# A change to a kernel

A Trainium2 kernel in raw Bass. Each change is traced through the code before it is run; then its result is given, and at the end why.

## The inputs

From the reference program:

~~~python
kernel_name = 'mk_sandwich_d1_jaxref_r4_17c95f'
~~~

The reference program's inputs, by name, type and shape:

~~~text
L0_attn_hidden_states: float32 [2, 2048, 256]
L0_attn_Wq: float32 [256, 256]
L0_attn_bq: float32 [256]
L0_attn_Wk: float32 [256, 256]
L0_attn_bk: float32 [256]
L0_attn_Wv: float32 [256, 256]
L0_attn_bv: float32 [256]
L0_attn_Wo: float32 [768, 256]
L0_attn_bo: float32 [256]
L0_attn_Wg: float32 [256, 3]
L0_attn_bg: float32 [3]
L0_attn_Wc: float32 [1024, 256]
L0_attn_bc: float32 [256]
L0_attn_Ws: float32 [256, 1]
L0_attn_bs: float32 [1]
L0_ffn_wqkv: float32 [2, 256, 1536]
L0_ffn_q_scale: float32 [2, 64]
L0_ffn_k_scale: float32 [2, 64]
L0_ffn_wo: float32 [2, 512, 256]
L0_ffn_ln_g: float32 [2, 256]
L0_ffn_ln_b: float32 [2, 256]
L0_ffn_w1: float32 [2, 256, 1364]
L0_ffn_b1: float32 [2, 1364]
L0_ffn_w2: float32 [2, 682, 256]
L0_ffn_b2: float32 [2, 256]
~~~

## The kernel

This version passes the check below. Parts that the changes do not touch are left out, as marked.

~~~python
from contextlib import ExitStack
import numpy as np
import concourse.bass as bass
from concourse import mybir
ALU = mybir.AluOpType
ACT = mybir.ActivationFunctionType
F32 = mybir.dt.float32
F32R = mybir.dt.float32r
AX_X = mybir.AxisListType.X
P = 128
B, N, D = 2, 2048, 256
DC = D // P
NB = B * N // P
BPB = N // P
# ... lines 15 to 17 left out
GT = GB * P
RATIO, SEL, WIN = 4, 128, 64
NCOMP = N // RATIO
SCALE = 0.25
WK = WIN + WIN // 2
ROUNDS = SEL // 8
DEPTH, HEADS, DH = 2, 8, 64
INNER = HEADS * DH
QK_SCALE = 8.0
# ... lines 27 to 33 stand in the diff
SHARE = 3 * INNER // (NG // 2)
SPLITS = 4 + NG // 2
def hs_slot(t):
    return t + t // BPB
def build(nc, x0, Wq, bq, Wk, bk, Wv, bv, Wo, bo, Wg, bg, Wc, bc, Ws, bs,
          wqkv, q_scale, k_scale, wo, ln_g, ln_b, w1, b1, w2, b2, rope_base, out):
    with ExitStack() as ctx:
        base = [(nc.sbuf_base + 63) // 64 * 64]
        def place(name, shape, dt=F32):
            size = 4 * int(np.prod(shape[1:]))
            at = base[0]
            base[0] += (size + 31) // 32 * 32
            assert base[0] <= nc.sbuf_top, (name, base[0])
            return nc.alloc_sbuf_tensor_at(name, shape, dt, offset=at)
        def sem(name):
            return ctx.enter_context(nc.semaphore(name))
        x_sb = place("x_sb", [P, NB, D])
        hs_attn = place("hs_attn", [P, NB + B, P])
        hs_ffn = place("hs_ffn", [P, NB + B, P])
        ident = place("ident", [P, P])
        mask_tab = place("mask_tab", [P, 2, P])
        mask_odd = place("mask_odd", [P, 2, P])
        mask_even = place("mask_even", [P, 2, P])
        neg_half = place("neg_half", [P, 16])
        warm = place("warm", [P, 1])
        raw = place("raw", [P, 3, 1536])
        qk_sc = place("qk_sc", [P, 2, DH])
        zero = place("zero", [P, 1])
        stage0_base = base[0]
        rope_at = base[0]
        rope = place("rope", [P, BPB, 2, 2, DH])
        wqkv_at = base[0]
        wqkv_hi = place("wqkv_hi", [P, DC, 3 * INNER], F32R)
        wqkv_lo = place("wqkv_lo", [P, DC, 3 * INNER], F32R)
        wo_sb = place("wo_sb", [P, INNER // P, D])
# ... lines 69 to 72 left out
        sc_x = place("sc_x", [P, 2, 2, DH])
        ln_gb = place("ln_gb", [P, 2, DC])
        b1_sb = place("b1_sb", [P, 2, FC])
        b2_sb = place("b2_sb", [P, D])
        work_base = base[0]
        h_in = place("h_in", [P, DC, P])
        hT_hi = place("hT_hi", [P, DC, P], F32R)
# ... lines 80 to 89 stand in the diff
        neg_max = place("neg_max", [P, HEADS])
        psums = place("psums", [P, HEADS])
        pinv = place("pinv", [P, HEADS])
        pT = place("pT", [P, 2, 4 * P])
        oT = place("oT", [P, INNER // P, P])
# ... lines 95 to 165 left out
        c_max = place("c_max", [P, 4])
        sel_m = place("sel_m", [P, 2, P])
        cT = place("cT", [P, DC, B * NCOMP + B * P])
        bank = ctx.enter_context(nc.psum_tensor("bank", [P, 8, 512], F32))
        x1_dram = nc.dram_tensor("x1_scratch", [NB, P, D], F32, kind="Internal").ap()
# ... lines 171 to 176 stand in the diff
            eng.drain().then_inc(phase_done, 1)
        def await_phase(eng, n):
            eng.wait_ge(phase_done, 5 * n)
            settle(eng)
        def end_phase(eng, n):
# ... lines 182 to 262 left out
        kv_zero = sem("kv_zero")
        h_staged = sem("h_staged")
        mask_set = sem("mask_set")
        hT_ps = sem("hT_ps")
        hT_hi_ready = sem("hT_hi_ready")
        hT_lo_ready = sem("hT_lo_ready")
        qk_raw = [sem("q_raw"), sem("k_raw")]
        v_raw = sem("v_raw")
        squares = [sem("squares_q"), sem("squares_k")]
        rotated = [sem("rotated_q"), sem("rotated_k")]
        ss_ready = [sem("ss_ready_q"), sem("ss_ready_k")]
        ss_floor = [sem("ss_floor_q"), sem("ss_floor_k")]
        r_ready = [sem("r_ready_q"), sem("r_ready_k")]
        z_ready = [sem("z_ready_q"), sem("z_ready_k")]
# ... lines 277 to 291 stand in the diff
        ot_ready = sem("ot_ready")
        wo_ps = sem("wo_ps")
        x_attn = sem("x_attn")
        hs_ffn_moved = sem("hs_ffn_moved")
# ... lines 296 to 452 left out
        def _(pool):
# ... lines 454 to 502 left out
            def double_norm_scale(b):
# ... lines 504 to 516 left out
                pool.tensor_scalar(m_t[:, 4:5], m_t[:, 3:4], 1e-5, 4.0, ALU.add, ALU.mult).then_inc(m_step, 1)
                pool.wait_ge(m_step, 7 * b + 6)
                pool.tensor_tensor(m_t[:, 5:6], m_t[:, 4:5], neg_half[:, 0:1], ALU.pow).then_inc(m_step, 1)
                pool.wait_ge(m_step, 7 * b + 7)
                pool.tensor_tensor(m_scale[:], m_t[:, 5:6], m_t[:, 0:1], ALU.mult).then_inc(m_scaled, 1)
# ... lines 522 to 525 left out
            with pool.Fori(0, NB - 2) as b:
# ... lines 527 to 532 left out
            for lay in range(DEPTH):
                pool.wait_ge(small_loaded, 64 * (lay + 1))
                settle(pool)
                pool.tensor_scalar(sc_x[:, 0, 0], qk_sc[:, 0], -QK_SCALE, None, ALU.mult).then_inc(sc_made, 1)
                pool.tensor_copy(sc_x[:, 0, 1], qk_sc[:, 1]).then_inc(sc_made, 1)
                for i, s in ((0, QK_SCALE), (1, -1.0)):
                    pool.tensor_scalar(sc_x[:, 1, i, 0:32], qk_sc[:, i, 32:64], s, None, ALU.mult).then_inc(sc_made, 1)
                    pool.tensor_scalar(sc_x[:, 1, i, 32:64], qk_sc[:, i, 0:32], -s, None, ALU.mult).then_inc(sc_made, 1)
                pool.wait_ge(sc_made, 18 + 6 * (lay + 1))
                sn = pT[:].rearrange("p a (t k d) -> p (a t) k d", k=2, d=32)
                for i, h in ((0, 0), (0, 1), (1, 0)):
# ... lines 544 to 581 stand in the diff
                        pool.wait_ge(nT_full, 2 * n + c + 1)
                        pool.wait_ge(nT_hi, 2 * n + c + 1)
                        settle(pool)
                        pool.tensor_tensor(h_lo[:, half, c], h_full[:, c], h_hi[:, half, c], ALU.subtract).then_inc(nT_lo, 1)
                n0 = lay * (NG + 1)
                pool.wait_ge(split_hi, SPLITS * lay + DC + 2)
                settle(pool)
                pool.tensor_tensor(w1_lo[:, 1], raw[:, 1, 0:2 * HID], w1_hi[:, 1], ALU.subtract)
# ... lines 590 to 594 left out
                def last_sum(g, i, load):
                    pool.wait_ge(f_norm, (g + 1) * GB)
                    pool.wait_ge(f_x1_loaded[i], 16 * load)
                    settle(pool)
                    pool.tensor_tensor(f_y[:, i], f_y[:, i], f_x1[:, i], ALU.add).then_inc(f_sum, 1)
                def group(u, i, before):
# ... lines 601 to 604 left out
                    pool.tensor_tensor(x_sb[:, bass.ds(g * GB, GB), :], x_sb[:, bass.ds(g * GB, GB), :],
                                       b2_sb[:, None, :].broadcast_to([P, GB, D]), ALU.add).then_inc(b2_added, 1)
# ... lines 607 to 633 left out
        def _(act):
# ... lines 635 to 692 left out
            def win_exp(j):
                act.wait_ge(win_m, j + 1)
                act.activation(pw[:], pw[:], ACT.Exp, bias=w_max[:, 0:1], scale=-1.0,
# ... lines 696 to 701 left out
            with act.Fori(0, NB) as j:
                act.wait_ge(win_pt_ps, j + 1)
                act.activation(pTw[0:WK, :], bank[0:WK, 4, 0:P], ACT.Copy).then_inc(win_pt, 1)
                act.wait_ge(win_c_ps, j + 1)
                act.activation(cTw[:], bank[:, 5, 0:2 * P].rearrange("p (m q) -> p m q", m=DC), ACT.Copy).then_inc(win_c, 1)
                win_exp(j + 1)
                win_front(j + 2)
                win_qk(j + 2)
            end_phase(act, 3)
            act.wait_ge(raw_attn, 16)
            for c in range(DC):
# ... lines 713 to 779 stand in the diff
                for c in range(DC):
                    act.activation(w1_hi[:, c], raw[:, c, 0:2 * HID], ACT.Copy).then_inc(split_hi, 1)
                raw_w2 = raw[:, 2, :].rearrange("p (c n) -> p c n", n=D)
                act.activation(w2_hi[0:FW, 0:FC - 1], raw_w2[0:FW, 0:FC - 1], ACT.Copy).then_inc(split_hi, 1)
                act.activation(w2_hi[0:fw(FC - 1), FC - 1], raw_w2[0:fw(FC - 1), FC - 1], ACT.Copy).then_inc(split_hi, 1)
                await_phase(act, 5 + 4 * lay)
                def norm_hi(n, half):
                    for c in range(DC):
                        act.wait_ge(nT_ps, 1 + n + 1)
                        act.activation(h_hi[:, half, c], bank[:, 6 + c], ACT.Identity, bias=ln_gb[:, 1, c:c + 1],
                                       scale=ln_gb[:, 0, c:c + 1]).then_inc(nT_hi, 1)
# ... lines 791 to 794 left out
                with act.Fori(0, NG // 2) as u:
# ... lines 796 to 813 left out
        def _(pe):
# ... lines 815 to 927 left out
            def win_scores(j):
                pe.wait_ge(win_q, 4 * j + 4)
                pe.wait_ge(win_k, 2 * j + 2)
                for m in range(DC):
                    mm = pe.matmul(bank[:, 3, 0:WK], qTw[:, m].rearrange("p a b -> p (a b)"), kTw[:, m], start=(m == 0), stop=(m == DC - 1))
                mm.then_inc(win_s, 1)
# ... lines 934 to 938 left out
            with pe.Fori(0, NB) as j:
                pe.wait_ge(win_p, j + 1)
                pe.transpose(bank[0:WK, 4, 0:P], pw[:], ident[:]).then_inc(win_pt_ps, 1)
                win_values(j + 1, 0)
                pe.wait_ge(win_pt, j + 1)
                for m in range(DC):
                    mm = pe.matmul(bank[:, 5, m * P:(m + 1) * P], vw[0:WK, m * P:(m + 1) * P], pTw[0:WK, :], start=True, stop=True)
                mm.then_inc(win_c_ps, 1)
# ... lines 947 to 950 left out
                pe.wait_ge(win_add, 1 + j)
                for m in range(DC):
                    mm = pe.matmul(bank[:, 6, 0:D], cTw[:, m], wo3_sb[:, 2 * DC + m], start=(m == 0), stop=(m == DC - 1))
                mm.then_inc(win_o, 1)
# ... lines 955 to 1059 stand in the diff
                    for c in range(DC):
                        for i in range(GB):
                            tr = pe.transpose(bank[:, 6 + c, i * P:(i + 1) * P], hn[:, i, c * P:(c + 1) * P], ident[:])
                    tr.then_inc(nT_ps, 1)
                def up(k, j, half):
# ... lines 1065 to 1067 left out
                    for to, first, done in ((0, HID, g_ps), (2, 0, a_ps)):
                        if to == 2 and j >= 2:
                            pe.wait_ge(act_ready, FC * k + j - 1)
                        cols = slice(first + j * FW, first + j * FW + w)
                        for c in range(DC):
                            pe.matmul(bank[0:w, to + j % 2], w1_hi[:, c, cols], h_hi[:, half, c], start=(c == 0), stop=False)
                            pe.matmul(bank[0:w, to + j % 2], w1_lo[:, c, cols], h_hi[:, half, c], start=False, stop=False)
                            mm = pe.matmul(bank[0:w, to + j % 2], w1_hi[:, c, cols], h_lo[:, half, c], start=False, stop=(c == DC - 1))
                        mm.then_inc(done, 1)
# ... lines 1077 to 1106 left out
        def _(dve):
# ... lines 1108 to 1293 left out
            for c in range(DC):
                dve.wait_ge(split_hi, c + 1)
                dve.tensor_tensor(wqkv_lo[:, c], raw[:, c], wqkv_hi[:, c], ALU.subtract)
            for lay in range(DEPTH):
                dve.wait_ge(sc_made, 18 + 6 * (lay + 1))
                cs = raw[:, 2, 0:BPB * 64].rearrange("p (t k d) -> p t k d", t=BPB, k=2)
                for i in range(2):
                    for h in range(2):
                        dve.tensor_tensor(rope[:, :, 0, i, 32 * h:32 * h + 32], cs[:, :, i, :],
                                          sc_x[:, 0, i, 32 * h:32 * h + 32][:, None, :].broadcast_to([P, BPB, 32]), ALU.mult)
                sn = pT[:].rearrange("p a (t k d) -> p (a t) k d", k=2, d=32)
# ... lines 1305 to 1408 stand in the diff
                        t = g * GB + b
                        dve.bn_stats(bst[:, b, 0], x_sb[:, t, 0:P]).then_inc(n_stats, 1)
                        dve.bn_stats(bst[:, b, 1], hs_ffn[:, t + t // BPB, :]).then_inc(n_stats, 1)
                    dve.wait_ge(n_stats, 2 * GB * (n + 1))
                    settle(dve)
                    for b in range(GB):
                        dve.bn_aggr(mv[:, b], bst[:, b].rearrange("p a s -> p (a s)")).then_inc(n_aggr, 1)
                def norm_apply(n, g):
                    dve.wait_ge(n_rs, n + 1)
                    dve.wait_ge(nT_ps, 1 + n)
                    settle(dve)
                    for b in range(GB):
                        t = g * GB + b
                        for c, src in enumerate((x_sb[:, t, 0:P], hs_ffn[:, t + t // BPB, :])):
                            dve.tensor_scalar(hn[:, b, c * P:(c + 1) * P], src, mv[:, b, 0:1], rstd[:, b:b + 1],
                                              ALU.subtract, ALU.mult).then_inc(n_norm, 1)
                def norm_full(n):
                    dve.wait_ge(nT_lo, 1 + 2 * n)
                    for c in range(DC):
                        dve.wait_ge(nT_hi, 2 * n + c + 1)
                        dve.tensor_scalar(h_full[:, c], bank[:, 6 + c], ln_gb[:, 0, c:c + 1], ln_gb[:, 1, c:c + 1], ALU.mult, ALU.add).then_inc(nT_full, 1)
# ... lines 1430 to 1513 left out
    half = np.arange(0, DH, 2, dtype=np.float32)
# ... lines 1515 to 1518 left out
    scale = base[None, :] ** (((t - N // 2) / 64.0).astype(np.float64))[:, None]
# ... lines 1520 to 1537 left out
~~~

## The check

Each version is built for the chip and then run in the instruction-level simulator with its race detector on. The run must end, and the outputs must be finite and agree with the reference within bounds. A version can fail by a data race, a semaphore race, a deadlock, NaN or inf, wrong values, a read of memory that it has not written, or a refusal by the build. The simulator fills memory that was never written with NaN and refuses most reads of bytes that still belong to an earlier tile.

## Change 1, to the kernel above

~~~diff
--- before.py
+++ after.py
@@ -27,7 +27,7 @@
 HID = 682
 FC = 6
 FW = 114
-BIG = 1e30
+BIG = 1e25
 MARK = -3.4e38
 def fw(j):
     return min(FW, HID - j * FW)
@@ -80,10 +80,10 @@
         hT_lo = place("hT_lo", [P, DC, P], F32R)
         qk_cos = place("qk_cos", [P, 2, INNER])
         qk_sin = place("qk_sin", [P, 2, INNER])
-        qk_sq = qk_sin
+        qk_sq = place("qk_sq", [P, 2, INNER])
         sumsq = place("sumsq", [P, 2 * HEADS])
-        rnorm = place("rnorm", [P, 2 * HEADS])
-        qT = place("qT", [P, HEADS // 2, 2, P])
+        rnorm = place("rnorm", [P, 3 * HEADS])
+        qT = place("qT", [P, HEADS // 2, P])
         kT = place("kT", [P, HEADS // 2, 2, P])
         v_sb = place("v_sb", [P, 2, INNER])
         prob = place("prob", [P, HEADS, 2, P])
@@ -171,6 +171,18 @@
         consts_ready = sem("consts_ready")
         phase_done = sem("phase_done")
         waited = sem("waited")
+        HIDDEN = (2, 3, 1, 0, 5, 4, 7, 6)
+        EXPED = (2, 3, 0, 1, 4, 7, 5, 6)
+        INVERTED = (1, 0, 2, 3)
+        P_DVE = (2, 0, 4, 6)
+        P_ACT = (3, 1, 5, 7)
+        TURNED = (1, 0, 3, 2)
+        def nth(order, k, x):
+            return len(order) * k + order.index(x) + 1
+        def live(n, lag):
+            return type(n) is not int or 0 <= n - lag < NB
+        def follows(b, n):
+            return type(b) is not int or b >= n
         def settle(eng):
             eng.sem_inc(waited, 1)
         def arrive(eng):
@@ -277,15 +289,14 @@
         qk_ready = [sem("q_ready"), sem("k_ready")]
         qkT_ps = [sem("qT_ps"), sem("kT_ps")]
         kT_ready = sem("kT_ready")
-        q_even = sem("q_even")
-        q_odd = sem("q_odd")
+        qT_ready = sem("qT_ready")
         v_ready = sem("v_ready")
-        s_ready = sem("s_ready")
+        s_ready = [sem("s_ready_a"), sem("s_ready_b")]
         masked = sem("masked")
         exped = sem("exped")
         inverted = sem("inverted")
-        p_even = sem("p_even")
-        p_odd = sem("p_odd")
+        p_dve = sem("p_dve")
+        p_act = sem("p_act")
         pt_ps = sem("pt_ps")
         pt_ready = sem("pt_ready")
         pv_done = sem("pv_done")
@@ -544,38 +555,45 @@
                     pool.tensor_tensor(rope[:, :, 1, i, 32 * h:32 * h + 32], sn[:, :, i, :],
                                        sc_x[:, 1, i, 32 * h:32 * h + 32][:, None, :].broadcast_to([P, BPB, 32]), ALU.mult)
                 end_phase(pool, 4 + 4 * lay)
-                def stage_h(t):
-                    pool.tensor_copy(h_in[:, 0], x_sb[:, t, 0:P]).then_inc(h_staged, 1)
-                    pool.tensor_copy(h_in[:, 1], hs_attn[:, t + t // BPB, :]).then_inc(h_staged, 1)
-                def front(f):
-                    for which in range(2):
-                        part = slice(which * HEADS, (which + 1) * HEADS)
-                        pool.wait_ge(ss_floor[which], f + 1)
+                k0 = lay * NB
+                def stage_h(b):
+                    if follows(b, 1):
+                        pool.wait_ge(hT_ps, k0 + b)
                         settle(pool)
-                        pool.tensor_tensor(rnorm[:, part], sumsq[:, part], neg_half[:, part], ALU.pow).then_inc(r_ready[which], 1)
-                        if which == 0:
-                            pool.wait_ge(rotated[0], 2 * f + 2)
-                            pool.tensor_tensor(qk_cos[:, 0], qk_cos[:, 0], qk_sin[:, 0], ALU.add).then_inc(z_ready[0], 1)
-                f0 = lay * (NB + 1)
-                stage_h(0)
+                    pool.tensor_copy(h_in[:, 0], x_sb[:, b, 0:P]).then_inc(h_staged, 1)
+                    pool.tensor_copy(h_in[:, 1], hs_attn[:, b + b // BPB, :]).then_inc(h_staged, 1)
+                def root(b, which, part):
+                    pool.wait_ge(ss_floor[which], k0 + b + 1)
+                    settle(pool)
+                    pool.tensor_tensor(rnorm[:, part * HEADS:(part + 1) * HEADS], sumsq[:, which * HEADS:(which + 1) * HEADS],
+                                       neg_half[:, 0:HEADS], ALU.pow).then_inc(r_ready[which], 1)
+                def add_up(b, which):
+                    pool.wait_ge(rotated[which], 2 * (k0 + b) + 2)
+                    settle(pool)
+                    pool.tensor_tensor(qk_cos[:, which], qk_cos[:, which], qk_sin[:, which], ALU.add).then_inc(z_ready[which], 1)
+                def next_mask(b):
+                    pool.wait_ge(masked, nth(HIDDEN, k0 + b, 6))
+                    settle(pool)
+                    pool.tensor_copy(mask_even[:, 1], mask_tab[:, ((b // 2 + 1) % (BPB // 2) + (BPB // 2 - 1)) // (BPB // 2)]).then_inc(mask_set, 1)
+                def step(n, i):
+                    if live(n, 2):
+                        root(n - 2, 1, 2)
+                        add_up(n - 2, 1)
+                        add_up(n - 2, 0)
+                    if live(n, 0):
+                        stage_h(n)
+                    if i == 1 and live(n, 3) and live(n, 1):
+                        next_mask(n - 3)
+                    if live(n, 2):
+                        root(n - 2, 0, i)
                 pool.tensor_copy(mask_even[:, 1], mask_tab[:, 0]).then_inc(mask_set, 1)
-                front(f0)
-                for t in (1, 2):
-                    pool.wait_ge(hT_ps, f0 + lay + t)
-                    settle(pool)
-                    stage_h(t)
-                with pool.Fori(0, NB // 2) as u:
+                for n in range(4):
+                    step(n, n % 2)
+                with pool.Fori(2, NB // 2) as u:
                     for i in range(2):
-                        t = u * 2 + i
-                        front(f0 + t + 1)
-                        if i == 0:
-                            pool.wait_ge(masked, (lay * NB + t + 1) * HEADS + 2 * lay)
-                            settle(pool)
-                            pool.tensor_copy(mask_even[:, 1], mask_tab[:, ((u + 1) % (BPB // 2) + (BPB // 2 - 1)) // (BPB // 2)]).then_inc(mask_set, 1)
-                        pool.wait_ge(hT_ps, f0 + lay + t + 3)
-                        pool.wait_ge(x_attn, 1 + lay * NB + t)
-                        settle(pool)
-                        stage_h((t + 3) % NB)
+                        step(u * 2 + i, i)
+                for n in range(NB, NB + 4):
+                    step(n, n % 2)
                 end_phase(pool, 5 + 4 * lay)
                 def norm_lo(n, half):
                     for c in range(DC):
@@ -713,67 +731,90 @@
                 act.activation(wqkv_hi[:, c], raw[:, c], ACT.Copy).then_inc(split_hi, 1)
             for lay in range(DEPTH):
                 act.wait_ge(x_made, NB)
-                act.activation(qT[:], zero[:, 0:1, None, None].broadcast_to([P, HEADS // 2, 2, P]), ACT.Copy).then_inc(kv_zero, 1)
                 act.activation(kT[:, :, 1], zero[:, 0:1, None].broadcast_to([P, HEADS // 2, P]), ACT.Copy).then_inc(kv_zero, 1)
                 act.activation(v_sb[:, 1], zero[:].broadcast_to([P, INNER]), ACT.Copy).then_inc(kv_zero, 1)
                 end_phase(act, 4 + 4 * lay)
-                def hi(g):
-                    act.wait_ge(hT_ps, g + 1)
-                    act.activation(hT_hi[:], bank[:, 5, 0:2 * P].rearrange("p (c t) -> p c t", c=DC), ACT.Copy).then_inc(hT_hi_ready, 1)
-                def square(f, which):
-                    act.wait_ge(qk_raw[which], f + 1)
+                k0 = lay * NB
+                def hi(b):
+                    act.wait_ge(hT_ps, k0 + b + 1)
+                    act.activation(hT_hi[:], bank[:, 3, 0:2 * P].rearrange("p (c t) -> p c t", c=DC), ACT.Copy).then_inc(hT_hi_ready, 1)
+                def square(b, which):
+                    act.wait_ge(qk_raw[which], k0 + b + 1)
+                    if follows(b, 1):
+                        act.wait_ge(ss_ready[which], k0 + b)
                     act.activation(qk_sq[:, which], bank[:, which], ACT.Square).then_inc(squares[which], 1)
-                def q_out(f):
-                    act.wait_ge(qkT_ps[0], f + 1)
-                    act.activation(qT[DH:P, :, 1, :], bank[DH:P, 0].rearrange("p (c t) -> p c t", t=P), ACT.Copy).then_inc(q_odd, 1)
-                def v_out(f, half):
-                    act.wait_ge(v_raw, f + 1)
+                def q_out(b):
+                    act.wait_ge(qkT_ps[0], k0 + b + 1)
+                    act.activation(qT[:], bank[:, 0].rearrange("p (c t) -> p c t", t=P), ACT.Copy).then_inc(qT_ready, 1)
+                def k_out(b, half):
+                    act.wait_ge(qkT_ps[1], k0 + b + 1)
+                    act.activation(kT[:, :, half], bank[:, 1].rearrange("p (c t) -> p c t", t=P), ACT.Copy).then_inc(kT_ready, 1)
+                def v_out(b, half):
+                    act.wait_ge(v_raw, k0 + b + 1)
+                    if follows(b, 1):
+                        act.wait_ge(pv_done, nth(TURNED, k0 + b - 1, 2))
                     act.activation(v_sb[:, half], bank[:, 2], ACT.Copy).then_inc(v_ready, 1)
-                def exponent(k, h):
-                    act.wait_ge(masked, HEADS * k + 2 * lay + h + 1)
+                def exponent(b, h):
+                    act.wait_ge(masked, nth(HIDDEN, k0 + b, h))
                     act.activation(prob[:, h], prob[:, h], ACT.Exp, bias=neg_max[:, h:h + 1], scale=-1.0,
                                    accum_out=psums[:, h:h + 1]).then_inc(exped, 1)
-                def weigh_odd(k, h):
-                    act.wait_ge(inverted, HEADS * k + h + 1)
-                    act.activation(prob[:, h], prob[:, h], ACT.Copy, scale=pinv[:, h:h + 1]).then_inc(p_odd, 1)
-                def probs_out(k, j):
-                    act.wait_ge(pt_ps, 4 * k + j + 1)
+                def weigh(b, h):
+                    act.wait_ge(inverted, nth(INVERTED, k0 + b, h // 2))
+                    act.activation(prob[:, h], prob[:, h], ACT.Copy, scale=pinv[:, h:h + 1]).then_inc(p_act, 1)
+                def probs_out(b, j):
+                    act.wait_ge(pt_ps, nth(TURNED, k0 + b, j))
                     if j >= 2:
-                        act.wait_ge(pv_done, 4 * k + j - 1)
-                    act.activation(pT[:, j % 2], bank[:, 5 + j % 2], ACT.Copy).then_inc(pt_ready, 1)
-                f0 = lay * (NB + 1)
-                hi(f0 + lay)
-                square(f0, 0)
-                square(f0, 1)
-                v_out(f0, 0)
-                hi(f0 + lay + 1)
-                act.wait_ge(kv_zero, 3 * lay + 3)
-                q_out(f0)
-                with act.Fori(0, NB // 2) as u:
+                        act.wait_ge(pv_done, nth(TURNED, k0 + b, j - 2))
+                    elif follows(b, 1):
+                        act.wait_ge(pv_done, nth(TURNED, k0 + b - 1, j + 2))
+                    act.activation(pT[:, j % 2], bank[:, 6 - j % 2], ACT.Copy).then_inc(pt_ready, 1)
+                def values_out(b):
+                    act.wait_ge(pv_done, nth(TURNED, k0 + b, 2))
+                    if follows(b, 1):
+                        act.wait_ge(wo_ps, k0 + b)
+                    act.activation(oT[:], bank[:, 7].rearrange("p (c t) -> p c t", t=P), ACT.Copy).then_inc(ot_ready, 1)
+                def step(n, i):
+                    if live(n, 2):
+                        exponent(n - 2, 3)
+                    if live(n, 3):
+                        probs_out(n - 3, 3)
+                        probs_out(n - 3, 2)
+                    if live(n, 2):
+                        exponent(n - 2, 0)
+                        exponent(n - 2, 1)
+                        weigh(n - 2, 3)
+                        v_out(n - 2, i)
+                        exponent(n - 2, 4)
+                        exponent(n - 2, 7)
+                        exponent(n - 2, 5)
+                        exponent(n - 2, 6)
+                    if live(n, 0):
+                        hi(n)
+                    if live(n, 2):
+                        weigh(n - 2, 1)
+                    if live(n, 1):
+                        k_out(n - 1, 1 - i)
+                        q_out(n - 1)
+                    if live(n, 0):
+                        square(n, 1)
+                    if live(n, 2):
+                        weigh(n - 2, 5)
+                        probs_out(n - 2, 1)
+                        weigh(n - 2, 7)
+                        probs_out(n - 2, 0)
+                    if live(n, 3):
+                        values_out(n - 3)
+                    if live(n, 0):
+                        square(n, 0)
+                    if live(n, 1):
+                        exponent(n - 1, 2)
+                for n in range(4):
+                    step(n, n % 2)
+                with act.Fori(2, NB // 2) as u:
                     for i in range(2):
-                        k = lay * NB + u * 2 + i
-                        f = f0 + u * 2 + i + 1
-                        for h in range(4):
-                            exponent(k, h)
-                        square(f, 0)
-                        weigh_odd(k, 1)
-                        exponent(k, 4)
-                        exponent(k, 5)
-                        square(f, 1)
-                        weigh_odd(k, 3)
-                        probs_out(k, 0)
-                        probs_out(k, 1)
-                        exponent(k, 6)
-                        exponent(k, 7)
-                        weigh_odd(k, 5)
-                        weigh_odd(k, 7)
-                        probs_out(k, 2)
-                        probs_out(k, 3)
-                        hi(f + lay + 1)
-                        act.wait_ge(pv_done, 4 * k + 4)
-                        act.activation(oT[:], bank[:, 7].rearrange("p (c t) -> p c t", t=P), ACT.Copy).then_inc(ot_ready, 1)
-                        q_out(f)
-                        v_out(f, 1 - i)
+                        step(u * 2 + i, i)
+                for n in range(NB, NB + 4):
+                    step(n, n % 2)
                 arrive(act)
                 act.activation(warm[:], warm[:], ACT.Gelu).then_inc(gate_exp, 1)
                 act.wait_ge(raw_ffn, 48 * (lay + 1))
@@ -955,105 +996,116 @@
             end_phase(pe, 3)
             for lay in range(DEPTH):
                 end_phase(pe, 4 + 4 * lay)
-                def transposes(g):
-                    pe.wait_ge(h_staged, 2 * (g + lay) + 2)
+                k0 = lay * NB
+                def transposes(b):
+                    pe.wait_ge(h_staged, 2 * (k0 + b) + 2)
+                    if follows(b, 2):
+                        pe.wait_ge(masked, nth(HIDDEN, k0 + b - 2, 6))
                     for c in range(DC):
-                        tr = pe.transpose(bank[:, 5, c * P:(c + 1) * P], h_in[:, c], ident[:])
+                        tr = pe.transpose(bank[:, 3, c * P:(c + 1) * P], h_in[:, c], ident[:])
                     tr.then_inc(hT_ps, 1)
-                def project(f, s):
-                    to, c = divmod(s, 2)
-                    if s == 0:
-                        pe.wait_ge(hT_hi_ready, f + lay + 1)
-                        pe.wait_ge(hT_lo_ready, f + lay + 1)
-                    if s == 4:
-                        pe.wait_ge(v_ready, 1 + f)
+                def project(b, to, free, done):
+                    if to == 1:
+                        pe.wait_ge(hT_hi_ready, k0 + b + 1)
+                        pe.wait_ge(hT_lo_ready, k0 + b + 1)
+                    if follows(b, 1):
+                        pe.wait_ge(free, k0 + b + (1 if to == 2 else 0))
                     cols = slice(to * INNER, (to + 1) * INNER)
-                    pe.matmul(bank[:, to], hT_hi[:, c], wqkv_hi[:, c, cols], start=(c == 0), stop=False)
-                    pe.matmul(bank[:, to], hT_hi[:, c], wqkv_lo[:, c, cols], start=False, stop=False)
-                    mm = pe.matmul(bank[:, to], hT_lo[:, c], wqkv_hi[:, c, cols], start=False, stop=(c == 1))
-                    if s in (1, 3):
-                        mm.then_inc(qk_raw[to], 1)
-                    if s == 5:
-                        mm.then_inc(v_raw, 1)
-                def turn_qk(f, which):
-                    pe.wait_ge(qk_ready[which], f + 1)
+                    for c in range(DC):
+                        pe.matmul(bank[:, to], hT_hi[:, c], wqkv_hi[:, c, cols], start=(c == 0), stop=False)
+                        pe.matmul(bank[:, to], hT_hi[:, c], wqkv_lo[:, c, cols], start=False, stop=False)
+                        mm = pe.matmul(bank[:, to], hT_lo[:, c], wqkv_hi[:, c, cols], start=False, stop=(c == DC - 1))
+                    mm.then_inc(done, 1)
+                def turn_qk(b, which):
+                    pe.wait_ge((z_ready[0], qk_ready[1])[which], k0 + b + 1)
                     for c in range(HEADS // 2):
                         tr = pe.transpose(bank[:, which, c * P:(c + 1) * P], qk_cos[:, which, c * P:(c + 1) * P], ident[:])
                     tr.then_inc(qkT_ps[which], 1)
-                def scores(k, j):
+                def scores(b, part):
+                    if part == 0:
+                        pe.wait_ge(kT_ready, k0 + b + 1)
+                        pe.wait_ge(qT_ready, k0 + b + 1)
+                        if follows(b, 1):
+                            pe.wait_ge(masked, nth(HIDDEN, k0 + b - 1, 6))
+                    else:
+                        pe.wait_ge(masked, nth(HIDDEN, k0 + b, 0))
+                    for j in (2 * part, 2 * part + 1):
+                        for e in range(2):
+                            rows64 = slice(e * DH, (e + 1) * DH)
+                            mm = pe.matmul(bank[:, 3 + e, (j % 2) * 2 * P:(j % 2 + 1) * 2 * P], qT[rows64, j],
+                                           kT[rows64, j].rearrange("p a b -> p (a b)"), start=True, stop=True)
+                    mm.then_inc(s_ready[part], 1)
+                def project_out(b, more):
+                    pe.wait_ge(ot_ready, k0 + b + 1)
+                    pe.wait_ge(pt_ready, nth(TURNED, k0 + b + (1 if more else 0), 3))
+                    for c in range(INNER // P):
+                        mm = pe.matmul(bank[:, 5, 0:D], oT[:, c], wo_sb[:, c], start=(c == 0), stop=(c == INNER // P - 1))
+                    mm.then_inc(wo_ps, 1)
+                def turn_probs(b, j):
+                    if j == 1 and follows(b, 2):
+                        pe.wait_ge(x_attn, k0 + b)
+                    if j == 0 and follows(b, 1):
+                        pe.wait_ge(pt_ready, nth(TURNED, k0 + b - 1, 2))
                     if j >= 2:
-                        pe.wait_ge(masked, HEADS * k + 2 * lay + 2 * j - 2)
-                    for e in range(2):
-                        mm = pe.matmul(bank[:, 3 + j % 2, e * 2 * P:(e + 1) * 2 * P], qT[:, j, e],
-                                       kT[:, j].rearrange("p a b -> p (a b)"), start=True, stop=True)
-                    mm.then_inc(s_ready, 1)
-                def project_out(k, c):
-                    mm = pe.matmul(bank[:, 6, 0:D], oT[:, c], wo_sb[:, c], start=(c == 0), stop=(c == INNER // P - 1))
-                    if c == INNER // P - 1:
-                        mm.then_inc(wo_ps, 1)
-                def turn_probs(k, j):
+                        pe.wait_ge(pt_ready, nth(TURNED, k0 + b, j - 2))
+                    for h in (2 * j, 2 * j + 1):
+                        if h % 2 == 0:
+                            pe.wait_ge(p_dve, nth(P_DVE, k0 + b, h))
+                        else:
+                            pe.wait_ge(p_act, nth(P_ACT, k0 + b, h))
+                        for c in range(2):
+                            tr = pe.transpose(bank[:, 6 - j % 2, ((h % 2) * 2 + c) * P:((h % 2) * 2 + c + 1) * P], prob[:, h, c], ident[:])
+                    tr.then_inc(pt_ps, 1)
+                def values(b, j):
                     if j == 1:
-                        pe.wait_ge(x_attn, 1 + k)
-                    if j >= 2:
-                        pe.wait_ge(pt_ready, 4 * k + j - 1)
-                    for h in (2 * j, 2 * j + 1):
-                        pe.wait_ge((p_even, p_odd)[h % 2], HEADS // 2 * k + j + 1)
-                        for c in range(2):
-                            tr = pe.transpose(bank[:, 5 + j % 2, ((h % 2) * 2 + c) * P:((h % 2) * 2 + c + 1) * P], prob[:, h, c], ident[:])
-                    tr.then_inc(pt_ps, 1)
-                def values(k, j):
-                    pe.wait_ge(pt_ready, 4 * k + j + 1)
+                        pe.wait_ge(v_ready, 1 + k0 + b + 1)
+                        if follows(b, 1):
+                            pe.wait_ge(ot_ready, k0 + b)
+                    pe.wait_ge(pt_ready, nth(TURNED, k0 + b, j))
                     for c in range(2):
                         for e in range(2):
                             h = 2 * j + e
                             mm = pe.matmul(bank[e * DH:(e + 1) * DH, 7, j * P:(j + 1) * P], v_sb[:, c, h * DH:(h + 1) * DH],
                                            pT[:, j % 2, (e * 2 + c) * P:(e * 2 + c + 1) * P], start=(c == 0), stop=(c == 1))
                     mm.then_inc(pv_done, 1)
-                f0 = lay * (NB + 1)
-                transposes(f0 + lay)
-                for s in range(6):
-                    project(f0, s)
-                transposes(f0 + lay + 1)
-                turn_qk(f0, 0)
-                turn_qk(f0, 1)
-                pe.wait_ge(kT_ready, f0 + 1)
-                pe.wait_ge(q_even, f0 + 1)
-                pe.wait_ge(q_odd, f0 + 1)
+                def step(n):
+                    if live(n, 3):
+                        values(n - 3, 2)
+                    if live(n, 4):
+                        project_out(n - 4, live(n, 3))
+                    if live(n, 1):
+                        project(n - 1, 2, v_ready, v_raw)
+                    if live(n, 0):
+                        transposes(n)
+                    if live(n, 1):
+                        turn_qk(n - 1, 1)
+                        turn_qk(n - 1, 0)
+                    if live(n, 2):
+                        turn_probs(n - 2, 1)
+                        turn_probs(n - 2, 0)
+                    if live(n, 0):
+                        project(n, 1, kT_ready, qk_raw[1])
+                    if live(n, 1):
+                        scores(n - 1, 0)
+                    if live(n, 0):
+                        project(n, 0, qT_ready, qk_raw[0])
+                    if live(n, 2):
+                        turn_probs(n - 2, 3)
+                        turn_probs(n - 2, 2)
+                        values(n - 2, 1)
+                        values(n - 2, 0)
+                    if live(n, 1):
+                        scores(n - 1, 1)
+                    if live(n, 2):
+                        values(n - 2, 3)
                 pe.wait_ge(wo_loaded, 16 * 8 * (lay + 1))
-                scores(lay * NB, 0)
-                with pe.Fori(0, NB // 2) as u:
+                for n in range(4):
+                    step(n)
+                with pe.Fori(2, NB // 2) as u:
                     for i in range(2):
-                        k = lay * NB + u * 2 + i
-                        f = f0 + u * 2 + i + 1
-                        scores(k, 1)
-                        project(f, 0)
-                        project(f, 1)
-                        scores(k, 2)
-                        project(f, 2)
-                        project(f, 3)
-                        scores(k, 3)
-                        turn_probs(k, 0)
-                        turn_probs(k, 1)
-                        values(k, 0)
-                        project(f, 4)
-                        values(k, 1)
-                        turn_probs(k, 2)
-                        turn_probs(k, 3)
-                        project(f, 5)
-                        values(k, 2)
-                        transposes(f + lay + 1)
-                        values(k, 3)
-                        turn_qk(f, 0)
-                        turn_qk(f, 1)
-                        pe.wait_ge(ot_ready, k + 1)
-                        project_out(k, 0)
-                        project_out(k, 1)
-                        project_out(k, 2)
-                        pe.wait_ge(kT_ready, f + 1)
-                        pe.wait_ge(q_even, f + 1)
-                        pe.wait_ge(q_odd, f + 1)
-                        scores(k + 1, 0)
-                        project_out(k, 3)
+                        step(u * 2 + i)
+                for n in range(NB, NB + 5):
+                    step(n)
                 end_phase(pe, 5 + 4 * lay)
                 def turn_norm(n):
                     pe.wait_ge(n_norm, 8 * (n + 1))
@@ -1305,104 +1357,104 @@
                 dve.tensor_tensor(rope[:, :, 1, 1, 32:64], sn[:, :, 1, :],
                                   sc_x[:, 1, 1, 32:64][:, None, :].broadcast_to([P, BPB, 32]), ALU.mult)
                 end_phase(dve, 4 + 4 * lay)
-                def lo(g):
-                    dve.wait_ge(hT_hi_ready, g + 1)
-                    dve.tensor_tensor(hT_lo[:], bank[:, 5, 0:2 * P].rearrange("p (c t) -> p c t", c=DC), hT_hi[:], ALU.subtract).then_inc(hT_lo_ready, 1)
-                def cosines(f, t, which):
-                    dve.wait_ge(squares[which], f + 1)
+                k0 = lay * NB
+                def lo(b):
+                    dve.wait_ge(hT_hi_ready, k0 + b + 1)
+                    dve.tensor_tensor(hT_lo[:], bank[:, 3, 0:2 * P].rearrange("p (c t) -> p c t", c=DC), hT_hi[:], ALU.subtract).then_inc(hT_lo_ready, 1)
+                def cosines(b, which):
+                    dve.wait_ge(squares[which], k0 + b + 1)
                     dve.tensor_tensor(qk_cos[:, which].rearrange("p (h d) -> p h d", d=DH), bank[:, which].rearrange("p (h d) -> p h d", d=DH),
-                                      rope[:, t % BPB, 0, which][:, None, :].broadcast_to([P, HEADS, DH]), ALU.mult).then_inc(rotated[which], 1)
-                def sines(t, which):
+                                      rope[:, b % BPB, 0, which][:, None, :].broadcast_to([P, HEADS, DH]), ALU.mult).then_inc(rotated[which], 1)
+                def sines(b, which):
+                    dve.wait_ge(squares[which], k0 + b + 1)
                     dve.tensor_tensor(qk_sin[:, which].rearrange("p (h a d) -> p h a d", a=2, d=DH // 2),
                                       bank[:, which].rearrange("p (h a d) -> p h a d", a=2, d=DH // 2)[:, :, ::-1, :],
-                                      rope[:, t % BPB, 1, which].rearrange("p (a d) -> p a d", a=2)[:, None, :, :].broadcast_to([P, HEADS, 2, DH // 2]),
+                                      rope[:, b % BPB, 1, which].rearrange("p (a d) -> p a d", a=2)[:, None, :, :].broadcast_to([P, HEADS, 2, DH // 2]),
                                       ALU.mult).then_inc(rotated[which], 1)
-                def sums(f, which):
-                    dve.wait_ge(squares[which], f + 1)
-                    dve.tensor_reduce(sumsq[:, which * HEADS:(which + 1) * HEADS], qk_sq[:, which].rearrange("p (h d) -> p h d", d=DH),
+                def sums(b, which):
+                    part = slice(which * HEADS, (which + 1) * HEADS)
+                    dve.wait_ge(squares[which], k0 + b + 1)
+                    dve.tensor_reduce(sumsq[:, part], qk_sq[:, which].rearrange("p (h d) -> p h d", d=DH),
                                       AX_X, ALU.add).then_inc(ss_ready[which], 1)
-                def floor_sums(f, which):
-                    part = slice(which * HEADS, (which + 1) * HEADS)
-                    dve.wait_ge(ss_ready[which], f + 1)
+                    dve.wait_ge(ss_ready[which], k0 + b + 1)
                     settle(dve)
                     dve.tensor_scalar(sumsq[:, part], sumsq[:, part], 1e-24, None, ALU.max).then_inc(ss_floor[which], 1)
-                def add_k(f):
-                    dve.wait_ge(rotated[1], 2 * f + 2)
-                    dve.tensor_tensor(qk_cos[:, 1], qk_cos[:, 1], qk_sin[:, 1], ALU.add).then_inc(z_ready[1], 1)
-                def normalise(f, which):
-                    dve.wait_ge(r_ready[which], f + 1)
-                    dve.wait_ge(z_ready[which], f + 1)
-                    z = qk_cos[:, which].rearrange("p (h d) -> p h d", d=DH)
-                    dve.tensor_tensor(z, z, rnorm[:, which * HEADS:(which + 1) * HEADS, None].broadcast_to([P, HEADS, DH]), ALU.mult).then_inc(qk_ready[which], 1)
-                def k_out(f, half):
-                    dve.wait_ge(qkT_ps[1], f + 1)
-                    dve.tensor_copy(kT[:, :, half], bank[:, 1].rearrange("p (c t) -> p c t", t=P)).then_inc(kT_ready, 1)
-                def q_even_out(f):
-                    dve.wait_ge(qkT_ps[0], f + 1)
-                    dve.tensor_copy(qT[0:DH, :, 0], bank[0:DH, 0].rearrange("p (c t) -> p c t", t=P)).then_inc(q_even, 1)
-                f0 = lay * (NB + 1)
-                def hide(i, k, h):
-                    mask = (mask_even, mask_odd)[i]
-                    dve.wait_ge(s_ready, 4 * k + lay + h // 2 + 1)
+                def normalise_k(b):
+                    dve.wait_ge(r_ready[1], k0 + b + 1)
+                    dve.wait_ge(z_ready[1], k0 + b + 1)
+                    z = qk_cos[:, 1].rearrange("p (h d) -> p h d", d=DH)
+                    dve.tensor_tensor(z, z, rnorm[:, 2 * HEADS:3 * HEADS, None].broadcast_to([P, HEADS, DH]), ALU.mult).then_inc(qk_ready[1], 1)
+                def hide(b, h, odd):
+                    mask = (mask_even, mask_odd)[odd]
+                    if h == 2:
+                        dve.wait_ge(r_ready[0], k0 + b + 1)
+                        if not odd:
+                            dve.wait_ge(mask_set, lay * (NB // 2) + b // 2 + 1)
+                    if h in (2, 5):
+                        dve.wait_ge(s_ready[h // 4], k0 + b + 1)
+                        settle(dve)
+                    dve.tensor_tensor_reduce(prob[:, h].rearrange("p a b -> p (a b)"),
+                                             bank[:, 3 + h % 2, (h // 2 % 2) * 2 * P:(h // 2 % 2 + 1) * 2 * P],
+                                             mask[:].rearrange("p a b -> p (a b)"), rnorm[:, odd * HEADS + h:odd * HEADS + h + 1], 3e38, ALU.add, ALU.min,
+                                             neg_max[:, h:h + 1]).then_inc(masked, 1)
+                def inverses(b, p, last):
+                    dve.wait_ge(exped, nth(EXPED, k0 + b, last))
+                    dve.reciprocal(pinv[:, 2 * p:2 * p + 2], psums[:, 2 * p:2 * p + 2]).then_inc(inverted, 1)
+                    dve.wait_ge(inverted, nth(INVERTED, k0 + b, p))
                     settle(dve)
-                    dve.tensor_tensor_reduce(prob[:, h].rearrange("p a b -> p (a b)"), bank[:, 3 + (h // 2) % 2, (h % 2) * 2 * P:(h % 2 + 1) * 2 * P],
-                                             mask[:].rearrange("p a b -> p (a b)"), 1.0, 3e38, ALU.add, ALU.min, neg_max[:, h:h + 1]).then_inc(masked, 1)
-                lo(f0 + lay)
-                for which in range(2):
-                    sums(f0, which)
-                    floor_sums(f0, which)
-                    cosines(f0, 0, which)
-                    sines(0, which)
-                lo(f0 + lay + 1)
-                add_k(f0)
-                normalise(f0, 0)
-                normalise(f0, 1)
-                q_even_out(f0)
-                k_out(f0, 0)
-                dve.wait_ge(mask_set, lay * (NB // 2 + 1) + 1)
-                hide(0, lay * NB, 0)
-                hide(0, lay * NB, 1)
-                with dve.Fori(0, NB // 2) as u:
-                    for i in range(2):
-                        t = u * 2 + i
-                        k = lay * NB + t
-                        f = f0 + t + 1
-                        def weigh(h):
-                            for e in range(2):
-                                dve.wait_ge(exped, HEADS * k + h + e + 1)
-                                dve.reciprocal(pinv[:, h + e:h + e + 1], psums[:, h + e:h + e + 1]).then_inc(inverted, 1)
-                            dve.wait_ge(inverted, HEADS * k + h + 1)
-                            dve.tensor_scalar(prob[:, h], prob[:, h], pinv[:, h:h + 1], None, ALU.mult).then_inc(p_even, 1)
-                        hide(i, k, 2)
-                        hide(i, k, 3)
+                def weigh(h):
+                    dve.tensor_scalar(prob[:, h], prob[:, h], pinv[:, h:h + 1], None, ALU.mult).then_inc(p_dve, 1)
+                def add_rows(b):
+                    dve.wait_ge(wo_ps, k0 + b + 1)
+                    dve.tensor_tensor(x_sb[:, b, :], bank[:, 5, 0:D], x_sb[:, b, :], ALU.add).then_inc(x_attn, 1)
+                def step(n, i):
+                    if live(n, 2):
+                        hide(n - 2, 7, i)
+                    if live(n, 1):
+                        cosines(n - 1, 0)
+                    if live(n, 2):
+                        hide(n - 2, 6, i)
+                    if live(n, 1):
+                        normalise_k(n - 1)
+                    if live(n, 2):
+                        inverses(n - 2, 0, 1)
+                        weigh(2)
                         weigh(0)
-                        weigh(2)
-                        hide(i, k, 4)
-                        hide(i, k, 5)
-                        sums(f, 0)
-                        cosines(f, t + 1, 0)
-                        floor_sums(f, 0)
-                        hide(i, k, 6)
-                        hide(i, k, 7)
-                        sines(t + 1, 0)
-                        sums(f, 1)
+                    if live(n, 4):
+                        add_rows(n - 4)
+                    if live(n, 0):
+                        lo(n)
+                    if live(n, 1):
+                        sums(n - 1, 0)
+                    if live(n, 2):
+                        inverses(n - 2, 2, 5)
+                        inverses(n - 2, 3, 6)
                         weigh(4)
                         weigh(6)
-                        floor_sums(f, 1)
-                        cosines(f, t + 1, 1)
-                        sines(t + 1, 1)
-                        add_k(f)
-                        normalise(f, 0)
-                        normalise(f, 1)
-                        q_even_out(f)
-                        k_out(f, 1 - i)
-                        lo(f + lay + 1)
-                        if i == 1:
-                            dve.wait_ge(mask_set, lay * (NB // 2 + 1) + u + 2)
-                        hide(1 - i, k + 1, 0)
-                        hide(1 - i, k + 1, 1)
-                        dve.wait_ge(wo_ps, k + 1)
-                        dve.tensor_tensor(x_sb[:, t, :], bank[:, 6, 0:D], x_sb[:, t, :], ALU.add).then_inc(x_attn, 1)
+                    if live(n, 0):
+                        sums(n, 1)
+                    if live(n, 1):
+                        hide(n - 1, 2, 1 - i)
+                        hide(n - 1, 3, 1 - i)
+                        hide(n - 1, 1, 1 - i)
+                    if live(n, 0):
+                        sines(n, 1)
+                    if live(n, 1):
+                        hide(n - 1, 0, 1 - i)
+                    if live(n, 0):
+                        sines(n, 0)
+                        cosines(n, 1)
+                    if live(n, 1):
+                        inverses(n - 1, 1, 3)
+                        hide(n - 1, 5, 1 - i)
+                        hide(n - 1, 4, 1 - i)
+                for n in range(4):
+                    step(n, n % 2)
+                with dve.Fori(2, NB // 2) as u:
+                    for i in range(2):
+                        step(u * 2 + i, i)
+                for n in range(NB, NB + 5):
+                    step(n, n % 2)
                 end_phase(dve, 5 + 4 * lay)
                 def norm_stats(n, g):
                     for b in range(GB):
~~~

### Trace

1. Hunks in order.
 - `BIG` goes from 1e30 to 1e25.
 - `qk_sq` gets its own [P,2,512] buffer, `rnorm` grows to 24 columns, and `qT` halves to [P,4,P].
 - Order tuples and the helpers `nth`, `live`, `follows` appear.
 - Semaphores: `q_even`/`q_odd` become `qT_ready`, `s_ready` splits in two, `p_even`/`p_odd` become `p_dve`/`p_act`.
 - Pool, act, pe and dve attention loops are rewritten as `step(n)` pipelines: 4 peeled steps, a Fori from 2 to 16, and 4 or 5 tail steps. hT moves to bank 3, probability transposes to banks 6 and 5, the output projection to bank 5.

2. Space. `qk_sq` adds 4096 bytes per partition, `rnorm` adds 32, `qT` drops from 4096 to 2048. Net growth is about 2080 bytes. The total cannot be formed, since places are left out, and `place` asserts on it. Growth is small.

3. Trips. NB=32. `Fori(2, 16)` gives u=2..15, so n=4..31. Peeled n=0..3, tail n=32..35 (36 on pe and dve). In the loop n is not an int, so `live` and `follows` are true, and at n=4 b=n-4=0. There `project_out(0, True)` and `add_rows(0)` belong. `follows` in the loop: `turn_probs(n-2)` has b≥2, `values_out(n-3)` has b≥1. All hold. In the tail at n=35, `live(35,4)` is b=31, `live(35,3)` is b=32, false; so `project_out(31, False)` runs at n=35, and n=36 has nothing live. At n=34 `project_out(30, True)` waits for TURNED 3 of b=31.

4. `nth` counts. HIDDEN is (2,3,1,0,5,4,7,6). The dve issues for batch b=n-1: 2,3,1,0,5,4 in step n, then 7,6 in step n+1. That matches, with no other hide between. EXPED (2,3,0,1,4,7,5,6): act does `exponent(n-1, 2)` at the end of the step, then 3,0,1,4,7,5,6. Matches. INVERTED (1,0,2,3): `inverses(n-1,1,3)`, then 0, 2, 3. P_DVE (2,0,4,6) and P_ACT (3,1,5,7) match. TURNED (1,0,3,2): pe turns 1,0,3,2; probs_out runs 1,0 then 3,2 next step; values run 1,0,3, then 2 next step. All match.

5. Can the four engines lock? Steady step n, with k0 omitted.
 - pe: values(n-3,2); project_out(n-4); project v(n-1); transposes(n); turn k,q(n-1); turn_probs 1,0(n-2); project k(n); scores a(n-1); project q(n); turn_probs 3,2; values 1,0; scores b(n-1); values 3.
 - values(n-3,2) needs act `probs_out(n-3,2)`, which needs pv_done for `values(n-3,0)`: earlier step. `probs_out(n-3,3)` needs pv for j=1: earlier.
 - act first does `exponent(n-2,3)`, needing hide 3 of the previous dve step. Fine.
 - project_out(n-4) needs `ot_ready` n-3, done by values_out(n-4) in act step n-1, which needs values(n-4,2), in pe step n-1. Fine.
 - project v(n-1) waits `v_ready` ≥ b+1, meaning v_out(n-2): v_out(b) raises to b+1 if kv_zero is separate, so b=n-1 waits n, while v_out(n-2) gives only n-1. The extra one must come from elsewhere: `values` also waits `1+k0+b+1`, and the old code waited `1 + f` in a like place, so an unseen prior increment of one is plausible (the old s==4 wait at f=0 demanded 1 before any v_out). The offset of one is thus in passing code: with it v_out(n-2) gives n. Layer 1 keeps the offset only if each layer adds 32; old layers added 33, with f0 = 33·lay, and new k0 = 32·lay. Consistent.

6. project v(n-1) therefore needs act v_out(n-2), same step, which needs exponents 0,1, `weigh(n-2,3)` and pv_done for `values(n-3,2)`: first on pe. weigh 3 needs inverses(n-2,1), end of dve step n-1, which needs exponent 3, at act's step-n start. Exponents 0,1 need hides from dve step n-1. `exponent 4` needs hide 4, end of dve step n-1; `exponent 7,5,6` need hide 7,6, first in dve step n. hide 7 and 6 need scores b(n-2), pe step n-1. Closes.

7. transposes(n) waits hide 6 of n-2, dve step n, before normalise. It needs h_staged: pool's `stage_h(n)` after root(n-2,1,2), add_up(n-2,1), add_up(n-2,0) under the lag written. But pe's turn_qk(n-1) in step n needs z_ready[0] for b=n-1 and qk_ready[1] for n-1. Pool at its step n adds up n-2, then stages n. Pool at step n+1 adds up n-1, then stages n+1. Pe step n: transposes(n) needs stage_h(n), then turn_qk(n-1) needs pool step n+1's first ops, root(n-1,1) and add_up(n-1,1/0). Those need sums(n-1,1), dve step n-1, and cosines(n-1,0), dve step n. No cycle: pool step n's last op `root(n-2,0,i)` needs ss_floor[0] for n-2, given by sums(n-2,0) in dve step n-1. `next_mask(n-3)` needs hide 6 of n-3, dve step n-1. Fine.

8. Tail of the pool: last b=31 is root/add_up at n=33, live. First: n=0 stages 0; n=1 stages 1 after hT_ps 1; n=2 does root(0,1). Fine.

9. dve step n: cosines(n-1,0) needs squares q(n-1), act step n-1. normalise_k(n-1) needs pool step n+1. inverses(n-2,0,1) needs exponent 1. weigh 2, 0. add_rows(n-4) needs wo_ps: early pe. lo(n) needs hi(n), act after exponent 6. sums(n-1,0). inverses 5 and 6 need exponents. sums(n,1) needs square(n,1) on act, after weigh(n-2,1), k_out(n-1), q_out(n-1). square k(n) needs project k(n) on pe, after turn_probs 1,0(n-2): needs p_dve 2,0 and p_act 3,1, all earlier; its `free` kT_ready n is k_out(n-1). Closes. hide(n-1,2) needs r_ready[0] for n-1: pool step n+1's last op, which stands after stage_h(n+1), needing hT_ps n+1, i.e. transposes(n): done. It also stands after next_mask(n-2), needing hide 6 of n-2, done. scores a(n-1) follows project k(n). sines(n,0) needs square(n,0): act after weigh 5, probs_out 1, weigh 7, probs_out 0(n-2), values_out(n-3). weigh 5,7 need inverses 2,3, earlier. square q(n) needs project q(n) after scores a. Closes. hide 5 needs scores b(n-1), after turn_probs 3,2 (weigh done; pt_ready for 1,0 done) and values 1,0, which wait ot_ready n-2 = values_out(n-3). Closes; scores b needs hide 0, before it.

10. Buffer reuse. Bank 3: hT(n) written after hide 6(n-2); scores a(n-1) overwrite it after project k(n) has waited `hT_lo_ready`; hide 6's bank 3 read and hide 7's bank 4 precede scores a. Within scores b, hides 2,3,1,0 precede. Bank 5: project_out(n-4) waits pt_ready of 3 at n-3; turn_probs 1 uses bank 5 (6-1) and waits x_attn n-2 for b=n-2, k0+b = n-2, but add_rows(n-4) gives only n-3 plus an offset. The old `x_attn` wait `1 + k` at batch k meant k done, so the same initial one applies: offset 1 gives n-2. Closes.

11. pT: probs_out(b,1) waits values(b-1,3), probs_out(b,0) waits values(b-1,2). prob[h] rewritten by hide h(n-1): prior readers are turn_probs of n-2; hide 2,3 wait scores a(n-1), issued after turn_probs 1,0, and matmuls complete in order per the Trainium skill's TensorE page. Hides 5,4,7,6 wait scores b after turn_probs 3,2. rnorm is double-buffered by parity: root(n-2,0,i) writes half n%2, hide uses `odd`=(n-2)%2. Last reader of n-4 is hide 6(n-4), dve step n-2; root(n-2,0) waits ss_floor[0] n-2, dve step n-1. Closes. neg_max h rewritten after exponent h: hide 0,1 via turn_probs order; psums likewise: exponent 2(n-1) after inverses 1(n-2), since weigh 3 waited it.

12. qk_cos q(n-1) by cosines must follow turn_qk(n-2,0): square q(n-1) waited project q(n-1), after it. sines(n,0) must follow add_up(n-1,0): project q(n) waits qT_ready n. qk_cos k: cosines(n,1) follow project k(n). Mask: `next_mask(n-3)` at odd n writes after even batch's last hide and is awaited by `mask_set ≥ b//2+1` at h=2; 1+15 sets per layer equals 16. next_mask at n=3..33 odd with live(n,1): n≤32, so n=3..31, 15 sets. Correct.

13. Values. q's norm becomes the scale of `tensor_tensor_reduce`, positioned where 1.0 stood; `rope` negates q, so scale·score plus mask, min, exp(-1) holds only if scale multiplies before the add. The old literal 1.0 does not show it. If scale applied to in0 op in1, the mask times rnorm: BIG 1e25 times rnorm (≥ about 1e-3, ≤1e12) stays large and below 3e38; the choice of 1e25 (1e12·1e25=1e37) fits that reading, and scaling a zero mask is harmless. Both readings give the softmax. BIG elsewhere remains huge.

14. kT and v halves: k_out(n-1, 1-i) gives parity b, v_out(n-2,i) parity b. kT[half] overwrite precedes scores(n-1) after scores b(n-2): kT_ps comes after. v_out waits values(b-1,2), the last reader. `kv_zero` is no longer awaited by act; end_phase follows it, and v/kT are act-written. The changed increments, 2 instead of 3 per layer, would matter only at an unseen wait.

15. Riskiest access is the reuse of bank 5 by project_out and turn_probs, closed by `pe.wait_ge(x_attn, k0 + b)`. Residual doubt lies in unseen initial increments and the build's view of scalar operands. The forecast is a pass.

Verdict before the run: it passes the check (chance of passing: 73 in 100).

### Result

The version failed with a data race.

~~~text
PsumBankConflict: PSUM bank conflict (core 0): PE WRITE(bank) and the earlier DVE READ(bank) both use PSUM bank 5, partitions 0-31, and nothing orders them: the earlier instruction is DVE instruction #1789 and engine PE is only synchronized with DVE instructions through #1788.
Prior Instruction I-6972 : DVE TensorTensor wait:S[wo_ps]>=31 out=[dt.float32@x_sb_49_set+7680:[[8192, 128], [1, 256]]] in=[dt.float32@bank_set+2560:[[4096, 128], [1, 256]], dt.float32@x_sb_49_set+7680:[[8192, 128], [1, 256]]] op=AluOpType.add  update:S[x_attn]++1
Current Instruction I-4332 :  PE Matmult wait:S[pt_ready]>=127 out=[dt.float32@bank_set+2560:[[4096, 128], [1, 256]]] in=[dt.float32@wo_sb_64_set:[[1024, 128], [1, 256]], dt.float32@oT_89_set:[[512, 128], [1, 128]]] start_tensor_calc=True stop_tensor_calc=False tile_size=(128, 128) tile_position=(0, 0) 
~~~

## Trying a fix

The message pairs the bank 5 write of `project_out(31, False)` with the bank 5 read of `add_rows(30)`. The PE line's `pt_ready` 127 is 4*31+3, and the DVE line's `wo_ps` 31 is 30+1, both at layer 0. In the loop, `turn_probs(n-2, 1)` waits for `add_rows(n-4)` between two projections. The change's tail breaks that chain: at n=34 `live(34, 2)` is false, so `project_out(30)` runs at n=34 and `project_out(31)` at n=35 without an `x_attn` wait. The repair must supply batch 30's count, 1+k0+31-1+1, or 32 at layer 0; the extra one likely comes from a left-out increment, as the old `1 + k` wait needs it. `more` is false only there, so the wait belongs in `project_out`. The other printed bank hand-overs keep their waits in the tail.

~~~diff
--- before.py
+++ after.py
@@ -1039,4 +1039,6 @@
                     pe.wait_ge(ot_ready, k0 + b + 1)
                     pe.wait_ge(pt_ready, nth(TURNED, k0 + b + (1 if more else 0), 3))
+                    if not more:
+                        pe.wait_ge(x_attn, 1 + k0 + b)
                     for c in range(INNER // P):
                         mm = pe.matmul(bank[:, 5, 0:D], oT[:, c], wo_sb[:, c], start=(c == 0), stop=(c == INNER // P - 1))
~~~

The wait for 32, and 64 in layer 1, is met only after `add_rows(30)`, which itself needs just `wo_ps` from the earlier projection, so no cycle arises. The increment by `add_rows(31)` follows the wait. An offset above one would have left the loop's bank 5 reuse open earlier. No space changes. The remaining risk is a second fault in layer 1 or later phases, or values, that this race hid. Chance of passing: 82 in 100.

The patched version passed the check.

The run confirms the cause and the cure on the checked inputs, though the patched version was not run on a chip. The wait gives up only the overlap of `project_out(31)` with `add_rows(30)`, which was the fault, and keeps the change whole. The initial `x_attn` increment remains an inference about left-out lines. The same wait without `if not more:` but under `follows(b, 1)` would also do; in the loop it repeats order that already holds.

## Why change 1 failed

The rule is in the message and in the Trainium skill's PSUM page: a TensorE write and a VectorE read in one bank and quadrant must be ordered; where they overlap in time they raise `PSUM_COLLISION` and the read mostly gets wrong data. Before the change every batch had its own guard: `turn_probs(k, 1)` waited `1 + k` on `x_attn` ahead of `project_out(k, 0)` in the same trip. On a chip the collision needs the two to overlap in time; without overlap, a matmul that writes first would still hand `add_rows(30)` the sums of block 31 (not run).

The trace in hindsight. Step 10 went wrong. It took bank 5 only as `project_out` against `turn_probs`, checked the steady count of `pe.wait_ge(x_attn, k0 + b)`, and closed the bank with "Closes". Step 15 then named that line as the guard of the riskiest access. Both assumed that a `turn_probs` stands between every two projections.

Step 3 had already written down the counterexample, `project_out(30, True)` at n=34 and `project_out(31, False)` at n=35. Evaluating `live(n, 2)` at n=34 would have shown the guard gone. Step 8 walked the tail for the pool only.

The arithmetic of step 10 holds for steady trips. Step 13's "Both readings give the softmax" was left unproved, though the patched version keeps those lines and passes.

To carry over. When a software pipeline gets drain steps guarded by liveness tests, list for each reused PSUM bank the wait that orders each new write after the earlier reads, and check at every fill and drain step that this wait, or another ordering, is still there.
